# State-space convolution, routed low-rank experts and paged attention over 1024 tokens

A Trainium2 kernel in raw Bass, and a series of changes to it. Each change is traced through the code, then its result is given.

The kernel runs five hand-written queues over 1024 tokens in eight tiles of 128, and semaphores are the only order between queues. It first builds convolution taps from state-space parameters and applies them as matmuls on shifted copies. Routed experts follow, then query, key and value projections; the vector engine normalises and rotates the query and key heads in alternating halves of `M_RA` and `M_RB`. Attention then gathers each batch's cached keys and values by indirect DMA into two halves of `M_KT` and `M_V`, while the tensor, vector and scalar engines pipeline scores, softmax and outputs per key head. Counts such as `ab_ok`, `s_done`, `pt_done` and `o_done` tell each queue when a bank or half may be read or reused.

## The inputs

The reference program's inputs, by name, type and shape:

~~~text
x: float32 [32, 32, 512]
itok_B_8_3872: int32 [32]
itok_Bx16_0_63: int32 [32, 16]
itok_B_207_1644: int32 [32]
L0_cond_log_dt: float32 [32]
L0_cond_C: float32 [32, 64, 2]
L0_cond_log_A_real: float32 [32, 64]
L0_cond_A_imag: float32 [32, 64]
L0_cond_D: float32 [32]
L0_ffn_base_w: float32 [512, 512]
L0_ffn_base_b: float32 [512]
L0_ffn_A: float32 [64, 512]
L0_ffn_B: float32 [16, 512, 64]
L0_ffn_router_w: float32 [16, 512]
L1_cond_Wq: float32 [4096, 512]
L1_cond_Wk: float32 [1024, 512]
L1_cond_Wv: float32 [1024, 512]
L1_cond_Wo: float32 [512, 4096]
L1_cond_q_norm_w: float32 [128]
L1_cond_k_norm_w: float32 [128]
L1_cond_k_cache: float32 [64, 32, 8, 128]
L1_cond_v_cache: float32 [64, 32, 8, 128]
L1_ffn_gate_w: float32 [8, 512]
L1_ffn_lora_A: float32 [8, 64, 512]
L1_ffn_lora_B: float32 [8, 512, 64]
~~~

## The kernel

This version passes the check below. Parts that the changes do not touch are left out, as marked.

~~~python
from contextlib import ExitStack
import numpy as np
import concourse.bass as bass
from concourse import mybir
ALU = mybir.AluOpType
ACT = mybir.ActivationFunctionType
AX_X = mybir.AxisListType.X
F32 = mybir.dt.float32
I32 = mybir.dt.int32
U32 = mybir.dt.uint32
P = 128
B, S, HID = 32, 32, 512
TOK = B * S
NT = TOK // P
NJ = HID // P
BT4 = P // S
NSTATE = 64
E0, R0 = 16, 64
E1, R1 = 8, 64
D, HQ, HK = 128, 32, 8
REP = HQ // HK
PAGES, PSIZE, NPP = 64, 32, 16
L = NPP * PSIZE
KEYS = L + S
KR, KQ = 32, 16
KPAD = 640
SCALE = float(np.float32(1.0 / np.sqrt(D)))
EPS = 1e-6
MAGIC = 12582912.0
TWO_PI_HI = 6.28125
TWO_PI_LO = float(2.0 * np.pi - 6.28125)
INV_TWO_PI = float(1.0 / (2.0 * np.pi))
PI_F = float(np.float32(3.1415925))
LN2_HI = 0.693359375
LN2_LO = float(np.log(2.0) - 0.693359375)
NEG = -1e30
C_ID = 0
C_F = C_ID + P
C_FR = C_F + NJ
C_M = C_FR + NJ
C_S = C_M + KR + KQ
C_P = C_S + 1
C_IF = C_P + 1
C_POS = C_IF + D // 2
C_S0 = C_POS + KEYS
NCONST = C_S0 + (E0 // 2) * P
# ... lines 47 to 64 left out
KB = 256
SLOT = 16 // 2 * KB
M_WK, M_WV = 16 * KB, 32 * KB
M_U, M_Y, M_BW, M_BT = 48 * KB, 64 * KB, 80 * KB, 88 * KB
M_WQ = 48 * KB
M_OT, M_QT, M_KT, M_V = 16 * KB, 32 * KB, 40 * KB, 74 * KB
M_END = 114 * KB
def adaln_program(nc, x, len0, table, seqlens, log_dt, Cc, log_A, A_im, Dskip, base_w, base_b, ffnA, ffnB,
                  router_w, Wq, Wk, Wv, Wo, qnw, knw, k_cache, v_cache, gate_w, lora_A, lora_B, const, out, scratch):
    def dap(t, offset, dims):
        return bass.AP(t.tensor, offset, dims)
# ... lines 76 to 83 left out
    with ExitStack() as ctx:
        def sb(name, cols, dt=F32, rows=P):
            return ctx.enter_context(nc.sbuf_tensor(name, [rows, cols], dt))
        def sem(name):
            return ctx.enter_context(nc.semaphore(name))
        cst = sb("cst", NCONST)
        A_ = sb("A_", 64 * KB)
        M_ = sb("M_", M_END)
# ... lines 92 to 105 left out
        PS = ctx.enter_context(nc.psum_tensor("PS", [P, 8 * 512], F32))
        def v(t, offset, *dims, p0=0, rows=P, dt=None):
            pitch = t[:, :].ap[0][0]
            return bass.AP(t, p0 * pitch + offset, [[pitch, rows], *[list(d) for d in dims]])
        def bank(k, cols=512, off=0, rows=P):
            return PS[0:rows, k * 512 + off:k * 512 + off + cols]
# ... lines 112 to 136 left out
        ss_ok, nw_ok, rs_ok = sem("ss_ok"), sem("nw_ok"), sem("rs_ok")
        ab_ok, rot_ok, rt_done, rt_cp, v_cp = (sem(n) for n in ("ab_ok", "rot_ok", "rt_done", "rt_cp", "v_cp"))
        st_out = [sem("st_out0"), sem("st_out1")]
        idx_ok, kv_in, q_in = sem("idx_ok"), [sem("kv_in0"), sem("kv_in1")], [sem("q_in0"), sem("q_in1")]
        idc_ok, mrow_ok, seqc_ok = sem("idc_ok"), sem("mrow_ok"), sem("seqc_ok")
        zero_ok, pz_ok = sem("zero_ok"), sem("pz_ok")
        s_done, sm_ok, nm_ok, e_ok, p_ok = (sem(n) for n in ("s_done", "sm_ok", "nm_ok", "e_ok", "p_ok"))
# ... lines 144 to 146 left out
        def raw(par, k, j, rows=P):
            return v(M_, par * SLOT + k * 512 + j * P, [1, P], rows=rows)
        def slot_all(par):
            return v(M_, par * SLOT, [512, 4], [1, 512])
        def rows_of(w, first):
            return dap(w, first * 512, [[512, P], [P * 512, 4], [1, 512]])
        def dst_small(j):
            return small[:, j * 152:(j + 1) * 152]
        def wide(t, offset):
            return v(t, offset, [1, 512])
        A_PC, A_T, A_BIG = 1024, 1280, 2048
        A_EM = A_BIG + 5 * 768
        A_SR = A_BIG + 7 * 768
        A_X = 32 * KB
        A_KQ = 60 * KB
        NX = KR + KQ
        A_Z1, A_CT, A_RH, A_SM = 0, 40 * KB, 44 * KB, 48 * KB
        A_RP = 16 * KB
        A_TB, A_SQ, A_SK, A_SV = 0, 16 * KB, 48 * KB, 56 * KB
        M_SQ, M_XT, M_RA, M_RB = 0, 4 * KB, 8 * KB, 12 * KB
        M_S, M_P, M_AT, M_MR = 0, 2 * KEYS, 2 * KEYS + 2 * 640, 2 * KEYS + 2 * 640 + 512
        KTB, VB = 17 * 256, 5 * 1024
        block = ctx.enter_context(nc.Block())
        @block.sync
        def _(sp):
# ... lines 172 to 176 left out
            sp.dma_start(leni[:, :], dap(len0, 0, [[0, P], [1, B]])).then_inc(len_in, 16)
            sp.dma_start(v(stat, 0, [1, S], rows=1), dap(Dskip, 0, [[S, 1], [1, S]])).then_inc(d_in, 16)
            sp.dma_start(v(A_, A_X, [HID, NT], [1, HID]), dap(x, 0, [[HID, P], [P * HID, NT], [1, HID]])).then_inc(x_in, 16)
            def slot(par, n, src):
                if not isinstance(n, int) or n >= 2:
                    sp.wait_ge(tp_done, n * 4 - 4)
                sp.dma_start(slot_all(par), src).then_inc(slot_in[par], 16)
            def slot_experts(par, n, w, first):
                sp.wait_ge(tp_done, n * 4 - 4)
                for e in range(8):
                    sp.dma_start(v(M_, par * SLOT + e * R0, [512, 4], [1, R0]),
                                 dap(w, (first + e) * HID * R0, [[R0, P], [P * R0, 4], [1, R0]])).then_inc(slot_in[par], 16)
# ... lines 189 to 199 left out
            def keys(i):
                for half in range(2):
                    slot(half, i * 2 + 8 + half,
                         dap(k_cache, i * (512 * HK * D) + half * 512, [[HK * D, P], [P * HK * D, 4], [1, 512]]))
                sp.wait_ge(tp_act, i * 4 + 20)
                sp.wait_ge(tp_dve, i * 4 + 20)
                sp.dma_start(dap(kT, i * (16 * P * 256), [[256, P], [P * 256, 16], [1, 256]]),
                             v(M_, M_Y, [256, 16], [1, 256])).then_inc(kst_out, 16)
            with sp.Fori(0, 4) as i:
                keys(i)
# ... lines 210 to 214 left out
            def tile_store(t, par):
                sp.wait_ge(rt_cp, t * 10 + 10)
                sp.wait_ge(v_cp, t * 2 + 2)
                sp.dma_start(dap(qT, t * (4 * P * HQ * S), [[HQ * S, P], [P * HQ * S, 4], [1, HQ * S]]),
                             v(A_, A_SQ + 16 * KB * par, [HQ * S, 4], [1, HQ * S])).then_inc(st_out[par], 16)
                sp.dma_start(dap(knT, t * (4 * P * HK * S), [[HK * S, P], [P * HK * S, 4], [1, HK * S]]),
                             v(A_, A_SK + 4 * KB * par, [HK * S, 4], [1, HK * S])).then_inc(st_out[par], 16)
                sp.dma_start(dap(vn, t * (P * HK * D), [[HK * D, P], [1, HK * D]]),
                             v(A_, A_SV + 4 * KB * par, [1, HK * D])).then_inc(st_out[par], 16)
# ... lines 224 to 235 left out
            def batch_load(b, par, first=False):
                if not first:
                    sp.wait_ge(o_done, b * HK - HK)
                sp.dma_start(v(M_, M_QT + par * HQ * S, [1, HQ * S]), dap(qT, b * (P * HQ * S), [[HQ * S, P], [1, HQ * S]])).then_inc(q_in[par], 16)
                sp.dma_start(v(M_, M_KT + par * KTB + L * HK, [1, HK * S]), dap(knT, b * (P * HK * S), [[HK * S, P], [1, HK * S]])).then_inc(q_in[par], 16)
                sp.dma_start(v(M_, M_V + par * VB + 4096, [1, HK * D], rows=S), dap(vn, b * (S * HK * D), [[HK * D, S], [1, HK * D]])).then_inc(q_in[par], 16)
# ... lines 242 to 255 left out
            sp.wait_ge(out_done, 16 * NT)
        @block.gpsimd
        def _(pool):
            pool.dma_start(cst[:, :], const).then_inc(cst_in, 16)
            with nc.allow_non_contiguous_dma(reason="a column of 512 numbers"):
                pool.dma_start(biasc[:, :], dap(base_b, 0, [[1, P], [P, NJ]])).then_inc(cst_in, 16)
            pool.dma_start(seqi[:, :], dap(seqlens, 0, [[0, P], [1, B]])).then_inc(seq_in, 16)
            pool.wait_ge(x_in, 16)
            for t in range(NT):
                nc.gpsimd.tensor_copy(v(M_, M_Y + t * HID, [P, NJ], [1, P]),
                                      v(A_, A_X + t * HID + P - 1, [P, NJ], [-1, P])).then_inc(xrev_ok, 1)
            zeros = idxv[0:S, 0:P - 1].bitcast(F32)
            nc.gpsimd.memset(zeros, 0.0).then_inc(zero_ok, 1)
            pool.wait_ge(zero_ok, 1)
            pool.dma_start(dap(kpad, 0, [[KPAD, S], [1, P - 1]]), zeros).then_inc(pad_out, 16)
            pool.wait_ge(taps_sb, 1)
            pool.dma_start(dap(kpad, P - 1, [[KR, KQ], [KPAD, S], [1, KR]]), v(A_, A_KQ, [KR, S], [1, KR], rows=KQ)).then_inc(taps_out, 16)
            pool.wait_ge(taps_out, 16)
            pool.wait_ge(pad_out, 16)
            pool.wait_ge(xt_done, NT)
            for g in range(4):
                pool.dma_start(v(A_, g * 8 * 512, [512, 8], [1, 512]),
                               dap(kpad, g * 8 * KPAD, [[1, P], [KPAD, 8], [1, 512]])).then_inc(hank_in[g], 16)
            pool.wait_ge(conv_done, 8)
            pool.wait_ge(conv_cp, 8)
            pool.dma_start(tabi[:, :], dap(table, 0, [[0, P], [1, B * NPP]])).then_inc(tab_in, 16)
            pool.dma_start(v(A_, A_RP + 5 * 512, [1, D]), dap(qnw, 0, [[0, P], [1, D]])).then_inc(nw_in, 16)
            pool.dma_start(v(A_, A_RP + 5 * 512 + D, [1, D]), dap(knw, 0, [[0, P], [1, D]])).then_inc(nw_in, 16)
            pool.wait_ge(x1_ok, 2 * NJ)
            pool.wait_ge(tp_done, 96)
            def tile(t, par):
                if not isinstance(t, int) or t >= 2:
                    pool.wait_ge(pj_done, t * 12 - 12)
                nc.gpsimd.tensor_copy(v(M_, M_XT + par * 512, [P, NJ], [1, P]),
                                      v(x1T, t * P, [TOK, NJ], [1, P])).then_inc(xt_ok, 1)
            def sums(t):
                for c in range(10):
                    q = c % 2
                    pool.wait_ge(ab_ok, t * 10 + c + 1)
                    nc.gpsimd.tensor_tensor(wide(M_, M_RA + q * 512), wide(M_, M_RA + q * 512),
                                            wide(M_, M_RB + q * 512), ALU.add).then_inc(rot_ok, 1)
            def two_tiles(i):
                tile(i * 2 + 1, 1)
                sums(i * 2)
                tile(i * 2 + 2, 0)
                sums(i * 2 + 1)
            tile(0, 0)
            two_tiles(0)
            with pool.Fori(1, 3) as i:
                two_tiles(i)
            tile(7, 1)
            sums(6)
            sums(7)
            pool.wait_ge(pj_done, NT * 12)
            pool.wait_ge(kst_out, 64)
            for par in range(2):
                nc.gpsimd.memset(v(M_, M_V + par * VB + 4096, [1, 1024]), 0.0).then_inc(zero_ok, 1)
            pool.wait_ge(idx_ok, 1)
            def gather(t, k):
                par = k % 2
                b = t * BT4 + k
                first = isinstance(t, int)
                if not first:
                    pool.wait_ge(kv_in[par], t * 640 - 320 + 320 * (k // 2))
                nc.gpsimd.tensor_copy(idc[:, k * 20:k * 20 + 16], v(tabi, b * NPP, [1, NPP])).then_inc(idc_ok, 1)
                nc.gpsimd.tensor_copy(idc[:, k * 20 + 16:k * 20 + 20], v(idxv, b * 4, [1, 4])).then_inc(idc_ok, 1)
                if not first or k >= 2:
                    pool.wait_ge(o_done, b * HK - HK)
                pool.wait_ge(idc_ok, b * 2 + 2)
                nc.gpsimd.tensor_tensor(stat[:, 61:62], cst[:, 0:1], cst[:, 0:1], ALU.add)
                for s in range(NPP):
                    nc.gpsimd.indirect_dma_start(
                        v(M_, M_KT + par * KTB + s * 256, [1, 256]), None, kT,
                        bass.IndirectOffsetOnAxis(ap=idc[:, k * 20 + s:k * 20 + s + 1].bitcast(U32), axis=0)).then_inc(kv_in[par], 16)
                for s in range(4):
                    nc.gpsimd.indirect_dma_start(
                        v(M_, M_V + par * VB + s * 1024, [1, 1024]), None, v_cache.rearrange("a b c d -> (a b) (c d)"),
                        bass.IndirectOffsetOnAxis(ap=idc[:, k * 20 + 16 + s:k * 20 + 17 + s].bitcast(U32), axis=0)).then_inc(kv_in[par], 16)
            for k in range(BT4):
                gather(0, k)
            with pool.Fori(1, NT) as t:
                for k in range(BT4):
                    gather(t, k)
        @block.tensor
        def _(pe):
            def tp(o, i, rows=P):
                return nc.tensor.transpose(o, i, cst[0:rows, C_ID:C_ID + rows])
            def mm(o, l, r, start, stop):
                return nc.tensor.matmul(o, l, r, start=start, stop=stop)
            def slot_jobs(par, n, landed, small_slot=False):
                pe.wait_ge(slot_in[par], landed)
                for j in range(4):
                    if not isinstance(n, int) or n >= 1:
                        pe.wait_ge((tp_act, tp_dve)[j % 2], n * 2 - 1 + j // 2)
                    for k in range(2 if small_slot else 4):
                        rows = E0 + E1 if small_slot and k else P
                        last = tp(bank(j, rows, k * P), raw(par, k, j, rows), rows)
                    last.then_inc(tp_done, 1)
            pe.wait_ge(cst_in, 32)
            pe.wait_ge(par_in, 64)
            pe.wait_ge(par_t, 1)
            i16 = cst[0:16, C_ID:C_ID + 16]
            for c, src in enumerate((v(A_, 256, [1, P], rows=16), v(A_, 576, [1, P], rows=16), v(A_, 384, [1, P], rows=16),
                                     v(A_, 0, [2, P], rows=16), v(A_, 1, [2, P], rows=16))):
                last = nc.tensor.transpose(bank(7, 16, 16 * c), src, i16)
            last.then_inc(par_c, 1)
            pe.wait_ge(x_in, 16)
            for t in range(NT):
                q = t % 2
                if t >= 2:
                    pe.wait_ge(xf_cp, t - 1)
                for j in range(NJ):
                    last = tp(bank(q, P, j * P), v(A_, A_X + t * HID + j * P, [1, P]))
                last.then_inc(xf_done, 1)
                pe.wait_ge(xrev_ok, t + 1)
                if t >= 2:
                    pe.wait_ge(xr_cp, t - 1)
                for j in range(NJ):
                    last = tp(bank(2 + q, P, j * P), v(M_, M_Y + t * HID + j * P, [1, P]))
                last.then_inc(xt_done, 1)
            pe.wait_ge(taps_in, 1)
            for g in range(2):
                for hh in range(16):
                    o = bank(5 + g, KR, hh * KR, rows=KQ)
                    for c in range(2):
                        last = mm(o, v(A_, A_SR + c * 256 + hh * KQ, [1, KQ], p0=64 * g, rows=64),
                                  v(A_, A_EM + c * 768 + hh * NX, [1, KR], p0=64 * g, rows=64), c == 0, c == 1)
            last.then_inc(taps_ps, 1)
            pe.wait_ge(xf_cp, NT)
            pe.wait_ge(xr_cp, NT)
            slot_jobs(0, 0, 64, small_slot=True)
            for n, landed in ((1, 16), (2, 192), (3, 144), (4, 208), (5, 160), (6, 224), (7, 176)):
                slot_jobs(n % 2, n, landed)
            with pe.Fori(0, 4) as i:
                slot_jobs(0, i * 2 + 8, i * 16 + 240)
                slot_jobs(1, i * 2 + 9, i * 16 + 192)
            for h in range(S):
                g, q = h // 4, h % 4
                if q == 0:
                    if g == 0:
                        pe.wait_ge(taps_sb, 1)
                    if g >= 4:
                        pe.wait_ge(conv_cp, g - 3)
                if h % 8 == 0:
                    pe.wait_ge(hank_in[h // 8], 16)
                for d in range(NJ):
                    last = mm(bank(4 + g % 4, (NJ - d) * B, q * P + d * B),
                              v(A_, h * 512 + d * P, [1, P]),
# ... lines 404 to 417 left out
            def weights_to_experts(n, e):
                pe.wait_ge(cw_ok, n + 1)
                for t in range(NT):
                    last = tp(bank(2 + t // 4, P, (t % 4) * P, rows=e), v(A_, A_SM + 14 * P + t * e, [1, e]))
                last.then_inc(ct_done, 1)
# ... lines 423 to 426 left out
            for half in range(2):
                for a in range(E0 // 2):
                    n = half * 8 + a
                    if n >= 2:
                        pe.wait_ge(z_ok, n - 1)
                    mm(bank(2 + n % 2), v(cst, C_S0 + a * P, [1, P], rows=E0),
                       v(A_, A_CT + half * 512, [1, 512], rows=E0), True, True).then_inc(bc_done, 1)
            for half in range(2):
# ... lines 435 to 461 left out
            def project_tile(t, par, first):
                pe.wait_ge(xt_ok, t + 1)
                for k in range(12):
                    o = bank(4 + k % 2)
                    if k < 2:
                        if not first:
                            pe.wait_ge(v_cp, t * 2 + k - 1)
                    else:
                        pe.wait_ge(ab_ok, t * 10 + k - 1)
                    for j in range(NJ):
                        if k < 8:
# ... lines 473 to 479 left out
                    if k >= 2:
                        pe.wait_ge(rot_ok, t * 10 + k - 1)
                        if not first or k >= 4:
                            pe.wait_ge(rt_cp, t * 10 + k - 3)
                        for a in range(4):
# ... lines 485 to 498 left out
            def attend_tile(t, first):
                def scores(u):
                    k, h = u // HK, u % HK
                    par = k % 2
                    if h == 0:
                        pe.wait_ge(kv_in[par], t * 640 + 320 * (k // 2 + 1))
                        pe.wait_ge(q_in[par], t * 96 + 48 * (k // 2 + 1))
                    if not first or u >= 2:
                        pe.wait_ge(sm_ok, t * 32 + u - 1)
                    q = v(M_, M_QT + par * HQ * S + h * P, [1, P])
                    mm(bank(2 * (u % 2)), q, v(M_, M_KT + par * KTB + h * S, [256, NPP], [1, S]), True, True)
                    mm(bank(2 * (u % 2) + 1, S), q, v(M_, M_KT + par * KTB + L * HK + h * S, [1, S]), True, True).then_inc(s_done, 1)
                def turn(u):
                    pe.wait_ge(p_ok, t * 32 + u + 1)
                    if not first or u >= 1:
                        pe.wait_ge(pt_cp, t * 32 + u)
                    for c in range(4):
                        tp(bank(4, P, c * P), v(M_, M_S + (u % 2) * KEYS + c * P, [1, P]))
                    tp(bank(5, P, 0, rows=S), v(M_, M_S + (u % 2) * KEYS + L, [1, S])).then_inc(pt_done, 1)
                def values(u):
                    par, h = (u // HK) % 2, u % HK
                    pe.wait_ge(pt_cp, t * 32 + u + 1)
                    if not first or u >= 1:
                        pe.wait_ge(o_cp, t * 32 + u)
                    for c in range(5):
                        last = mm(bank(6, P), v(M_, M_V + par * VB + c * 1024 + h * D, [1, D]),
                                  v(M_, M_P + (u % 2) * 640 + c * P, [1, P]), c == 0, c == 4)
                    last.then_inc(o_done, 1)
# ... lines 527 to 534 left out
                values(31)
                if not first:
                    pe.wait_ge(at_cp, t)
                pe.wait_ge(o_cp, t * 32 + 32)
# ... lines 539 to 581 left out
        def _(act):
            def copy(o, i):
                return nc.scalar.activation(o, i, ACT.Copy)
# ... lines 585 to 594 left out
            def even_jobs(n, dst):
                for j in (0, 2):
                    act.wait_ge(tp_done, n * 4 + j + 1)
                    copy(*dst(j)).then_inc(tp_act, 1)
            even_jobs(0, lambda j: (dst_small(j), bank(j, 152)))
# ... lines 600 to 606 left out
            def stage_keys(i):
                if not isinstance(i, int):
                    act.wait_ge(kst_out, i * 16)
                for half in range(2):
                    even_jobs(i * 2 + 8 + half, lambda j: (
                        v(M_, M_Y + (4 * half + j) * S, [256, 16], [1, S]), v(PS, j * 512, [S, 16], [1, S])))
# ... lines 613 to 615 left out
            def exp_logits(n, e):
                act.wait_ge(lx_ok, n + 1)
                nc.scalar.activation(v(A_, A_SM + P, [1, NT * e]), v(A_, A_SM, [1, NT * e]), ACT.Exp).then_inc(le_ok, 1)
# ... lines 619 to 632 left out
            def norm_tile(t, par):
# ... lines 634 to 636 left out
                for k in range(12):
# ... lines 638 to 652 left out
                    if k < 10:
                        act.wait_ge(ms_ok, t * 10 + k + 1)
                        nc.scalar.activation(stat[:, 32 + g * 4:36 + g * 4], stat[:, g * 4:g * 4 + 4], ACT.Sqrt).then_inc(sd_ok, 1)
            norm_tile(0, 0)
            norm_tile(1, 1)
# ... lines 658 to 665 left out
            def attend_tile(t):
                first = isinstance(t, int)
                def expo(u):
                    g = u % 2
                    act.wait_ge(nm_ok, t * 32 + u + 1)
                    s = v(M_, M_S + g * KEYS, [1, KEYS])
                    nc.scalar.activation(s, s, ACT.Exp, bias=stat[:, 4 + g:5 + g], accum_out=stat[:, 8 + g:9 + g]).then_inc(e_ok, 1)
                def turned(u):
                    act.wait_ge(pt_done, t * 32 + u + 1)
                    if not first or u >= 2:
                        act.wait_ge(o_done, t * 32 + u - 1)
                    copy(v(M_, M_P + (u % 2) * 640, [1, 640]), v(PS, 4 * 512, [1, 640])).then_inc(pt_cp, 1)
# ... lines 678 to 699 left out
        def _(dve):
            steps = [0]
            ve = nc.vector
            def link(ins):
                steps[0] += 1
                ins.then_inc(chain, 1)
                dve.wait_ge(chain, steps[0])
            def stt(o, a, s, b, op0, op1):
                return ve.scalar_tensor_tensor(out=o, in0=a, scalar=s, in1=b, op0=op0, op1=op1)
            def tt(o, a, b, op):
                return ve.tensor_tensor(o, a, b, op)
            def ts(o, a, s1, op0, s2=None, op1=None):
                return ve.tensor_scalar(o, a, s1, s2, op0, op1) if op1 is not None else ve.tensor_scalar(o, a, s1, None, op0)
            def exp_exact(dst, src, n, t0):
                y, k, r, q, p2 = (v(A_, A_T + t0 + 32 * a, [1, n]) for a in range(5))
                link(ts(y, src, 1.4426950408889634, ALU.mult, MAGIC, ALU.add))
                link(ts(k, y, MAGIC, ALU.subtract, -126.0, ALU.max))
                link(stt(r, k, -LN2_HI, src, ALU.mult, ALU.add))
                link(stt(r, k, -LN2_LO, r, ALU.mult, ALU.add))
                link(ts(q, r, 1.0 / 5040, ALU.mult))
                for c in (1.0 / 720, 1.0 / 120, 1.0 / 24, 1.0 / 6, 0.5, 1.0):
                    link(stt(q, q, c, r, ALU.add, ALU.mult))
                link(ts(v(A_, A_T + t0 + 32 * 4, [1, n]).bitcast(I32), k, 127.0, ALU.add, float(2 ** 23), ALU.mult))
                link(stt(dst, q, 1.0, p2, ALU.add, ALU.mult))
            def reduce_phase(ph, y, r, done):
                link(ts(y, ph, INV_TWO_PI, ALU.mult, MAGIC, ALU.add))
                link(ts(y, y, MAGIC, ALU.subtract))
                link(stt(r, y, -TWO_PI_HI, ph, ALU.mult, ALU.add))
                link(stt(r, y, -TWO_PI_LO, r, ALU.mult, ALU.add))
                ts(r, r, PI_F, ALU.min, -PI_F, ALU.max).then_inc(done, 1)
            dve.wait_ge(par_in, 64)
            ve.tensor_copy(v(A_, 576, [NSTATE, 2], [1, NSTATE], rows=16), v(A_, 512, [1, 2], [0, NSTATE], rows=16)).then_inc(par_t, 1)
            tf = tabi[:, :].bitcast(F32)
            def mk(offset, *dims):
                return bass.AP(tf.tensor, offset, [[tf.ap[0][0], P], *[list(d) for d in dims]])
# ... lines 735 to 750 left out
            big3 = lambda a: v(A_, A_BIG + 768 * a, [NX, 16], [1, NX])
            link(ve.tensor_copy(pc(0, 80), bank(7, 80)))
            exp_exact(tmp(5, 32), pc(0, 32), 32, 0)
            ar, dt, zr, zi = tmp(5), v(A_, A_T + 32 * 5 + 16, [1, 16]), tmp(6), tmp(7)
# ... lines 755 to 757 left out
            over = lambda a: v(A_, A_T + 32 * a, [1, 16], [0, NX])
            steps3 = v(cst, C_M, [0, 16], [1, NX])
            tt(big3(4), over(6), steps3, ALU.mult).then_inc(exp_arg, 1)
            link(tt(big3(0), over(7), steps3, ALU.mult))
# ... lines 762 to 779 left out
            link(tt(tmp(14), tmp(14), tmp(15), ALU.add))
            link(ve.reciprocal(tmp(14), tmp(14)))
            link(ts(tmp(14), tmp(14), 2.0, ALU.mult))
            link(tt(tmp(15), tmp(12), ar, ALU.mult))
# ... lines 784 to 809 left out
            k0 = v(A_, A_KQ, [KR, S], rows=1)
            tt(k0, k0, v(stat, 0, [1, S], rows=1), ALU.add).then_inc(taps_sb, 1)
            def odd_jobs(n, dst):
                for j in (1, 3):
                    dve.wait_ge(tp_done, n * 4 + j + 1)
                    ve.tensor_copy(*dst(j)).then_inc(tp_dve, 1)
            odd_jobs(0, lambda j: (dst_small(j), bank(j, 152)))
            odd_jobs(1, lambda j: (wide(M_, M_BW + j * 512), bank(j)))
# ... lines 818 to 823 left out
            def stage_keys(i):
                if not isinstance(i, int):
                    dve.wait_ge(kst_out, i * 16)
                for half in range(2):
                    odd_jobs(i * 2 + 8 + half, lambda j: (
                        v(M_, M_Y + (4 * half + j) * S, [256, 16], [1, S]), v(PS, j * 512, [S, 16], [1, S])))
            stage_keys(0)
            with dve.Fori(1, 4) as i:
                stage_keys(i)
            dve.wait_ge(kst_out, 64)
            for g in range(8):
                dve.wait_ge(conv_done, g + 1)
# ... lines 836 to 839 left out
            def route(n, e, eps, scale):
                a3 = lambda i: v(A_, A_SM + P * i, [e, NT], [1, e])
                c1 = lambda i: v(A_, A_SM + P * i, [1, NT])
                cb = lambda i: v(A_, A_SM + P * i, [1, NT], [0, e])
                num = v(cst, C_M, [0, NT], [1, e])
                dve.wait_ge(lg_done, n + 1)
                lg = v(PS, 4 * 512, [e, NT], [1, e])
                link(ve.tensor_reduce(c1(2), lg, AX_X, ALU.max))
                tt(a3(0), lg, cb(2), ALU.subtract).then_inc(lx_ok, 1)
                dve.wait_ge(le_ok, n + 1)
                link(ve.tensor_reduce(c1(3), a3(1), AX_X, ALU.add))
                link(ve.reciprocal(c1(3), c1(3)))
                link(tt(a3(4), a3(1), cb(3), ALU.mult))
                link(ve.tensor_reduce(c1(5), a3(4), AX_X, ALU.max))
                link(tt(a3(6), a3(4), cb(5), ALU.is_equal))
                link(stt(a3(6), a3(6), -64.0, num, ALU.mult, ALU.add))
                link(ve.tensor_reduce(c1(7), a3(6), AX_X, ALU.min))
                link(tt(a3(8), a3(6), cb(7), ALU.is_equal))
                link(stt(a3(9), a3(8), -2.0, a3(4), ALU.mult, ALU.add))
                link(ve.tensor_reduce(c1(10), a3(9), AX_X, ALU.max))
                link(tt(a3(11), a3(9), cb(10), ALU.is_equal))
                link(stt(a3(11), a3(11), -64.0, num, ALU.mult, ALU.add))
                link(ve.tensor_reduce(c1(12), a3(11), AX_X, ALU.min))
                link(tt(a3(11), a3(11), cb(12), ALU.is_equal))
                link(tt(a3(8), a3(8), a3(11), ALU.add))
                link(stt(c1(13), c1(5), eps, c1(10), ALU.add, ALU.add))
                link(ve.reciprocal(c1(13), c1(13)))
                link(stt(a3(8), a3(8), scale, a3(4), ALU.mult, ALU.mult))
                tt(a3(14), a3(8), cb(13), ALU.mult).then_inc(cw_ok, 1)
                dve.wait_ge(ct_done, n + 1)
                ve.tensor_copy(v(A_, A_CT, [1, TOK], rows=e), v(PS, 2 * 512, [1, TOK], rows=e)).then_inc(ct_cp, 1)
            route(0, E0, 1e-6, 0.5)
            dve.wait_ge(rh_cp, 2)
# ... lines 873 to 887 left out
            for q in range(4):
                r = dict(p0=S * q, rows=S)
                link(ts(v(idxv, 0, [1, B * 4], **r), v(tabi, q, [4, B * 4], **r), float(PSIZE), ALU.mult, v(cst, C_S, [1, 1], **r), ALU.add))
                link(ve.tensor_copy(v(stat, 40, [1, NT], **r), v(seqi, q, [4, NT], **r)))
            ts(tabi[:, :], tabi[:, :], float(P), ALU.mult, cst[:, C_P:C_P + 1], ALU.add).then_inc(idx_ok, 1)
            link(ts(stat[:, 40:40 + NT], stat[:, 40:40 + NT], cst[:, C_S:C_S + 1], ALU.add))
            link(ve.tensor_copy(seqf[:, :], seqi[:, :]))
            dve.wait_ge(y_done, 8)
            rp = lambda a: v(A_, A_RP + a * 512, [64, NT], [1, 64])
            rw = lambda a: wide(A_, A_RP + a * 512)
            link(tt(rp(4), v(stat, 40, [1, NT], [0, 64]), v(cst, C_IF, [0, NT], [1, 64]), ALU.mult))
            reduce_phase(rw(4), rw(1), rw(0), rope_arg)
            dve.wait_ge(nw_in, 32)
            wq, wk = A_RP + 5 * 512, A_RP + 5 * 512 + D
            link(ts(v(A_, wq, [1, D]), v(A_, wq, [1, D]), SCALE, ALU.mult))
            dve.wait_ge(rope_sin, 2)
            link(tt(rw(3), rw(3), rw(3), ALU.mult))
            link(ts(rw(3), rw(3), -2.0, ALU.mult, 1.0, ALU.add))
            link(ts(rw(4), rw(2), -1.0, ALU.mult))
            for c, w in enumerate((wq, wk)):
                wl, wh = (v(A_, w + 64 * a, [0, NT], [1, 64]) for a in range(2))
                to = lambda a: v(A_, A_TB + c * 256 + a * 64, [512, NT], [1, 64])
                link(tt(to(0), rp(3), wl, ALU.mult))
                link(tt(to(1), rp(3), wh, ALU.mult))
                link(tt(to(2), rp(4), wh, ALU.mult))
                link(tt(to(3), rp(2), wl, ALU.mult))
            dve.wait_ge(x1_out, 16)
            with dve.Fori(0, 4) as i:
                for par in range(2):
                    odd_jobs(i * 2 + 16 + par, lambda j: (wide(M_, i * 1024 + (M_WQ + j * 4096 + par * 512)), bank(j)))
            def norm_tile(t):
                def squares(k):
                    g = k % 2
                    s = stat[:, g * 4:g * 4 + 4]
                    dve.wait_ge(sq_ok, t * 10 + k + 1)
                    ve.tensor_reduce(s, v(M_, M_SQ + g * 512, [P, 4], [1, P]), AX_X, ALU.add).then_inc(ss_ok, 1)
                    dve.wait_ge(ss_ok, t * 10 + k + 1)
                    ts(s, s, 1.0 / D, ALU.mult, EPS, ALU.add).then_inc(ms_ok, 1)
                def rotate(k):
                    g = k % 2
                    ms, sd = stat[:, g * 4:g * 4 + 4], stat[:, 32 + g * 4:36 + g * 4]
                    y, z = stat[:, 16 + 8 * g:20 + 8 * g], stat[:, 20 + 8 * g:24 + 8 * g]
                    if not isinstance(t, int) or k >= 2:
                        dve.wait_ge(ab_ok, t * 10 + k - 1)
                    dve.wait_ge(sd_ok, t * 10 + k + 1)
                    ve.reciprocal(y, sd).then_inc(nw_ok, 1)
                    dve.wait_ge(nw_ok, t * 40 + 4 * k + 1)
                    tt(z, y, y, ALU.mult).then_inc(nw_ok, 1)
                    dve.wait_ge(nw_ok, t * 40 + 4 * k + 2)
                    stt(z, z, -0.5, ms, ALU.mult, ALU.mult).then_inc(nw_ok, 1)
                    dve.wait_ge(nw_ok, t * 40 + 4 * k + 3)
                    stt(y, z, 1.5, y, ALU.add, ALU.mult).then_inc(nw_ok, 1)
                    dve.wait_ge(nw_ok, t * 40 + 4 * k + 4)
                    if not isinstance(t, int) or k >= 2:
                        dve.wait_ge(rt_done, t * 10 + k - 1)
                    tb = A_TB + (256 if k >= 8 else 0)
                    for a in range(4):
                        r = stat[:, 16 + 8 * g + a:17 + 8 * g + a]
                        stt(v(M_, M_RA + g * 512 + a * P, [1, P]), bank(4 + g, P, a * P), r,
                            v(A_, t * 512 + tb, [1, P]), ALU.mult, ALU.mult)
                        last = stt(v(M_, M_RB + g * 512 + a * P, [64, 2], [1, 64]), v(PS, (4 + g) * 512 + a * P + 64, [-64, 2], [1, 64]), r,
                                   v(A_, t * 512 + (tb + P), [64, 2], [1, 64]), ALU.mult, ALU.mult)
                    last.then_inc(ab_ok, 1)
                for k in range(10):
                    squares(k)
                    if k >= 1:
                        rotate(k - 1)
                rotate(9)
            norm_tile(0)
            with dve.Fori(1, NT) as t:
                norm_tile(t)
            for par in range(2):
                dve.wait_ge(st_out[par], 48 * 4)
            with dve.Fori(0, 4) as i:
                for par in range(2):
                    odd_jobs(i * 2 + 24 + par, lambda j: (wide(A_, i * 4096 + (par * 2048 + j * 512)), bank(j)))
            dve.wait_ge(rt_cp, NT * 10)
            dve.wait_ge(v_cp, NT * 2)
            ve.memset(bank(5, P), 0.0).then_inc(pz_ok, 1)
            dve.wait_ge(tp_done, 128)
            def attend_tile(t):
                first = isinstance(t, int)
                ve.tensor_copy(seqc[:, :], v(seqf, t * BT4, [1, BT4])).then_inc(seqc_ok, 1)
                dve.wait_ge(seqc_ok, t + 1)
                mrow = v(M_, M_MR, [1, KEYS])
                def mask_max(u):
                    g, k = u % 2, u // HK
                    if u % HK == 0:
                        ts(mrow, v(cst, C_POS, [1, KEYS]), seqc[:, k:k + 1], ALU.is_ge, NEG, ALU.mult).then_inc(mrow_ok, 1)
                        dve.wait_ge(mrow_ok, t * BT4 + k + 1)
                    dve.wait_ge(s_done, t * 32 + u + 1)
                    if not first or u >= 2:
                        dve.wait_ge(pt_done, t * 32 + u - 1)
                    ve.memset(stat[:, 60:61], 0.0)
                    ve.tensor_tensor_reduce(v(M_, M_S + g * KEYS, [1, KEYS]), v(PS, g * 1024, [1, KEYS]), mrow, 1.0, -3.0e38,
                                            ALU.add, ALU.max, stat[:, g:g + 1]).then_inc(sm_ok, 1)
                    dve.wait_ge(sm_ok, t * 32 + u + 1)
                    ts(stat[:, 4 + g:5 + g], stat[:, g:g + 1], -1.0, ALU.mult).then_inc(nm_ok, 1)
                def normalise(u):
                    g = u % 2
                    dve.wait_ge(e_ok, t * 32 + u + 1)
                    ve.reciprocal(stat[:, 12 + g:13 + g], stat[:, 8 + g:9 + g]).then_inc(rs_ok, 1)
                    dve.wait_ge(rs_ok, t * 32 + u + 1)
                    s = v(M_, M_S + g * KEYS, [1, KEYS])
                    ts(s, s, stat[:, 12 + g:13 + g], ALU.mult).then_inc(p_ok, 1)
                def outputs(u):
                    k, h = u // HK, u % HK
                    dve.wait_ge(o_done, t * 32 + u + 1)
                    if u == 0 and not first:
                        dve.wait_ge(wo_done, t)
                    ve.tensor_copy(v(M_, M_OT + h * REP * P + k * S, [P, REP], [1, S]), v(PS, 6 * 512, [S, REP], [1, S])).then_inc(o_cp, 1)
                mask_max(0)
                for u in range(32):
                    if u + 1 < 32:
                        mask_max(u + 1)
                    normalise(u)
                    if u >= 2:
                        outputs(u - 2)
                outputs(30)
                outputs(31)
                dve.wait_ge(at_done, t + 1)
                ve.tensor_copy(v(x1T, t * P, [TOK, NJ], [1, P]), v(PS, 7 * 512, [P, NJ], [1, P])).then_inc(at_cp, 1)
            attend_tile(0)
            with dve.Fori(1, NT) as t:
                attend_tile(t)
            odd_jobs(32, lambda j: (wide(A_, j * 512), bank(j)))
            odd_jobs(33, lambda j: (wide(A_, 2048 + j * 512), bank(j)))
# ... lines 1015 to 1025 left out
_INS = ['x', 'itok_B_8_3872', 'itok_Bx16_0_63', 'itok_B_207_1644', 'L0_cond_log_dt', 'L0_cond_C', 'L0_cond_log_A_real',
# ... lines 1027 to 1029 left out
SCRATCH_KIND = "Internal"
def kernel(**inputs):
# ... lines 1032 to 1035 left out
    for name, a in [*((n, inputs[n]) for n in _INS), ("const", constants())]:
        a = np.ascontiguousarray(a)
        arrays[f"in_{name}"] = a
        args.append(nc.dram_tensor(f"in_{name}", a.shape, mybir.dt.from_np(a.dtype), kind="ExternalInput").ap())
    out = nc.dram_tensor("out_0", (B, S, HID), F32, kind="ExternalOutput").ap()
    def scratch(name, shape):
        return nc.dram_tensor(f"scratch_{name}", shape, F32, kind=SCRATCH_KIND).ap()
# ... lines 1043 to 1046 left out
~~~

## The check

Each version is built for the chip and then run in the instruction-level simulator with its race detector on. The run must end, and the outputs must be finite and agree with the reference within bounds. A version can fail by a data race (a PSUM bank conflict among them), a semaphore race, a deadlock, NaN or inf, wrong values, a read of memory that it has not written, or a refusal by the build. The simulator fills memory that was never written with NaN and refuses most reads of bytes that still belong to an earlier tile.

## Change 1, to the kernel above

~~~diff
--- before.py
+++ after.py
@@ -926,9 +926,7 @@
                 def rotate(k):
                     g = k % 2
                     ms, sd = stat[:, g * 4:g * 4 + 4], stat[:, 32 + g * 4:36 + g * 4]
-                    y, z = stat[:, 16 + 8 * g:20 + 8 * g], stat[:, 20 + 8 * g:24 + 8 * g]
-                    if not isinstance(t, int) or k >= 2:
-                        dve.wait_ge(ab_ok, t * 10 + k - 1)
+                    y, z = stat[:, 16:20], stat[:, 20:24]
                     dve.wait_ge(sd_ok, t * 10 + k + 1)
                     ve.reciprocal(y, sd).then_inc(nw_ok, 1)
                     dve.wait_ge(nw_ok, t * 40 + 4 * k + 1)
@@ -942,7 +940,7 @@
                         dve.wait_ge(rt_done, t * 10 + k - 1)
                     tb = A_TB + (256 if k >= 8 else 0)
                     for a in range(4):
-                        r = stat[:, 16 + 8 * g + a:17 + 8 * g + a]
+                        r = stat[:, 16 + a:17 + a]
                         stt(v(M_, M_RA + g * 512 + a * P, [1, P]), bank(4 + g, P, a * P), r,
                             v(A_, t * 512 + tb, [1, P]), ALU.mult, ALU.mult)
                         last = stt(v(M_, M_RB + g * 512 + a * P, [64, 2], [1, 64]), v(PS, (4 + g) * 512 + a * P + 64, [-64, 2], [1, 64]), r,
~~~

The change makes `rotate` keep `y` and `z` in `stat[:, 16:24]` for both parities, reads `r` from there, and removes its wait on `ab_ok`. Two things are to be checked: whether every `stt` of one `rotate` has read `r` before the next `rotate`'s `reciprocal` overwrites `stat[:, 16:20]`, and whether the remaining `rt_done` wait protects the reused halves of `M_RA` and `M_RB`.

`norm_tile` issues `squares(k)` and then `rotate(k - 1)`, so through k = 9 a `squares`, with its wait on `ss_ok`, stands between two `rotate` calls. The tail differs: `rotate(8)` is followed directly by `rotate(9)`.

In tile 0, `rotate(8)` last waits for its own work at `nw_ok` 36, which covers the final write of `y`. Its eight `stt` reads of `r` come after that and are signalled by `ab_ok` at 9, for which `rotate(9)` does not wait; the wait that the diff deletes asked for 8, the end of `rotate(7)`, which was enough while `y` alternated by parity. `rotate(9)` opens with `sd_ok` at 10. That square root was released by `ms_ok` from `squares(9)`, issued before `rotate(8)`. Its `reciprocal` therefore writes columns 16 to 19 with nothing waiting for those reads. The Trainium skill's page "VectorE: DVE Perf Modes" says the drain between operations is no data-visibility fence.

`dve.wait_ge(rt_done, t * 10 + k - 1)` counts chunk k - 2, the earlier user of the same `M_RA` and `M_RB` halves. It stands behind the `reciprocal`, so it cannot order the write to `stat`, and the race remains.

Verdict: it fails with a data race.

Result: the version failed with a data race.

~~~text
RaceCondition: Single-core race (core 0)
WRITE(stat) without proper synchronization with prior op READ(stat) which is DVE instruction #392, but this WRITE is only synchronized with DVE instructions through #390.
Prior Instruction I-5962 : DVE TensorScalarPtr out=[dt.float32@M__set+3072:[[29184, 128], [1, 128]]] in=[dt.float32@PS_set+2112:[[4096, 128], [-64, 2], [1, 64]], dt.float32@stat_set+16:[[64, 128], [1, 1]], dt.float32@A__set+384:[[16384, 128], [1, 128]]] op0=AluOpType.mult reverse0=False op1=AluOpType.mult reverse1=False apply_transpose=False is_tensor_scalar_addr=False is_scalar_tensor_tensor=True is_tensor_tensor_scan=False negate_second_output=False 
Current Instruction I-5970 : DVE Reciprocal wait:S[sd_ok]>=10 out=[dt.float32@stat_set+16:[[64, 128], [1, 4]]] in=[dt.float32@stat_set+36:[[64, 128], [1, 4]]]  update:S[nw_ok]++1
~~~

## Change 2, to the kernel above

~~~diff
--- before.py
+++ after.py
@@ -978,7 +978,6 @@
                     dve.wait_ge(s_done, t * 32 + u + 1)
                     if not first or u >= 2:
                         dve.wait_ge(pt_done, t * 32 + u - 1)
-                    ve.memset(stat[:, 60:61], 0.0)
                     ve.tensor_tensor_reduce(v(M_, M_S + g * KEYS, [1, KEYS]), v(PS, g * 1024, [1, KEYS]), mrow, 1.0, -3.0e38,
                                             ALU.add, ALU.max, stat[:, g:g + 1]).then_inc(sm_ok, 1)
                     dve.wait_ge(sm_ok, t * 32 + u + 1)
~~~

The change removes the memset of `stat[:, 60:61]` that stood in `mask_max` just before `tensor_tensor_reduce`. Two things are to be checked: whether no instruction reads `stat[:, 60:61]` or relies on that memset having run, and whether the waits on `mrow_ok`, `s_done` and `pt_done` alone order `tensor_tensor_reduce` against the accesses to `mrow`, `PS` and `M_S`.

The removed memset wrote column 60 and carried no `then_inc`, so no count moves. The softmax chain is `stat[:, g:g + 1]` from the reduce, `4 + g` from the negation, `8 + g` from `expo` and `12 + g` from `normalise`. With `g` 0 or 1, all lie below column 14. The reduce itself takes `PS`, `mrow` and two constants, so the chain takes neither a value nor an order from the memset.

`mrow` is rewritten when `u % HK == 0`, after the `sm_ok` wait that finished the previous reduce, and `mrow_ok` at `t * BT4 + k + 1` is awaited at once. `s_done` is raised by the second matmul of `scores(u)`. The Trainium skill's page "TensorE: Matmul & The Clock Gate" says matmuls complete in program order, so all 512 + 32 columns are in, and the banks are refilled only after `sm_ok` for u - 2. `pt_done` at `t * 32 + u - 1` counts `turn(u - 2)`, which itself waited on `p_ok`. That frees the `M_S` half, so each access is ordered.

Verdict: it passes the check.

Result: the version passed the check.

## Change 3, to the kernel above

~~~diff
--- before.py
+++ after.py
@@ -319,10 +319,9 @@
                     pool.wait_ge(kv_in[par], t * 640 - 320 + 320 * (k // 2))
                 nc.gpsimd.tensor_copy(idc[:, k * 20:k * 20 + 16], v(tabi, b * NPP, [1, NPP])).then_inc(idc_ok, 1)
                 nc.gpsimd.tensor_copy(idc[:, k * 20 + 16:k * 20 + 20], v(idxv, b * 4, [1, 4])).then_inc(idc_ok, 1)
+                pool.wait_ge(idc_ok, b * 2 + 2)
                 if not first or k >= 2:
                     pool.wait_ge(o_done, b * HK - HK)
-                pool.wait_ge(idc_ok, b * 2 + 2)
-                nc.gpsimd.tensor_tensor(stat[:, 61:62], cst[:, 0:1], cst[:, 0:1], ALU.add)
                 for s in range(NPP):
                     nc.gpsimd.indirect_dma_start(
                         v(M_, M_KT + par * KTB + s * 256, [1, 256]), None, kT,
~~~

The change moves the `idc_ok` wait in `gather` ahead of the `o_done` wait and removes the `tensor_tensor` that wrote `stat[:, 61:62]`. Two things are to be checked: whether both copies into `idc` are complete before any indirect DMA reads its offsets, and whether the `o_done` wait still holds those DMAs until the `M_KT` and `M_V` halves they overwrite have been read.

Two `tensor_copy` calls fill the 20 columns of `idc` for a gather, each adding one to `idc_ok`, and gather number `b` waits for `b * 2 + 2`. The Trainium skill's page "GPSIMD Engine Reference" says consecutive Pool instructions are no barrier between the cores and a wait on the producer's completion semaphore is needed; this wait is that one. It stands ahead of all 20 indirect DMAs, and its own queue has already issued both copies, so it cannot deadlock. The removed `tensor_tensor` raised no semaphore and fed none of the DMA operands, so the offsets stay ordered.

`o_done` at `b * HK - HK` is 8(b - 1). `values(u)` raises it once per head, eight per batch, so the count ends batch b - 2, the previous user of the half `k % 2`. The final `values` of that batch has read `M_V`. Its scores read `M_KT` earlier, through `s_done`, `nm_ok`, `e_ok`, `p_ok`, `pt_done` and `pt_cp`. Batches 0 and 1 follow `pj_done` at 96. The DMAs overwrite only halves already read.

Verdict: it passes the check.

Result: the version passed the check.
